# A change to a kernel

A Trainium2 kernel in Tile for eight cores. Each change is traced through the code before it is run; then its result is given, and at the end why.

## The inputs

From the reference program:

~~~python
kernel_name = 'mk_xattn_ffn_d1_seqx_r8_de2672'
~~~

The reference program's inputs, by name, type and shape, before any split over the cores:

~~~text
x: bfloat16 [32, 64, 256]
ctx_1024: bfloat16 [32, 64, 128]
fside_BxSx2_0: bfloat16 [32, 64, 2]
L0_xattn_Wq: bfloat16 [256, 256]
L0_xattn_Wkv: bfloat16 [128, 512]
L0_xattn_Wout: bfloat16 [256, 256]
L0_xattn_bout: bfloat16 [256]
L0_ffn_gamma: bfloat16 [256]
L0_ffn_beta: bfloat16 [256]
L0_ffn_mu: bfloat16 [256, 16, 128]
L0_ffn_scale: bfloat16 [1]
L0_ffn_W1: bfloat16 [16, 256, 64]
L0_ffn_b1: bfloat16 [16, 64]
L0_ffn_W2: bfloat16 [16, 64, 256]
L0_ffn_b2: bfloat16 [16, 256]
~~~

## The kernel

This version passes the check below.

~~~python
import math
from contextlib import ExitStack
import concourse.bass as bass
from concourse import mybir
from concourse.masks import make_identity
FP = mybir.dt.float32
BF = mybir.dt.bfloat16
ACT = mybir.ActivationFunctionType
ALU = mybir.AluOpType
AX = mybir.AxisListType
CORES = ("core_a", "core_b", "hbm")
SCALE = 1.0 / math.sqrt(8.0)
MAGIC = 1.5 * 2.0**23
def input_shard_spec():
    return {
        "x": (CORES, None, None),
        "ctx_1024": (CORES, None, None),
        "fside_BxSx2_0": (CORES, None, None),
    }
def kernel(tc, ins, outs):
    nc = tc.nc
    out = outs[0][:, :, :]
    ins = {n: h[(slice(None),) * len(h.shape)] for n, h in ins.items()}
    with ExitStack() as es:
        es.enter_context(nc.allow_low_precision(reason="bf16 operands"))
        es.enter_context(nc.allow_non_contiguous_dma(reason="small vectors"))
        sb = es.enter_context(tc.sbuf_pool(name="sb", bufs=1))
        ps = es.enter_context(tc.psum_pool(name="ps", bufs=1))
        def T(shape, dt, name):
            return sb.tile(shape, dt, name=name)
        def PA(shape, dt=FP, name="pa"):
            return ps.tile(shape, dt, name=name, tag="a", bufs=4)
        def PB(shape, dt=FP, name="pb"):
            return ps.tile(shape, dt, name=name, tag="b", bufs=2)
        every = T([128, 2, 8, 256], BF, "every")
        osb = T([128, 2, 256], BF, "osb")
        ccx = es.enter_context(
            tc.collective(replica_groups=[list(range(8))], shared_outs=[every[:]], sems=2)
        )
        es.enter_context(tc.manual_schedule())
        def load(name, shape, src):
            tl = T(shape, BF, name)
            nc.sync.dma_start(out=tl[:], in_=src)
            return tl
        x = load("x", [128, 2, 256], ins["x"].flatten().rearrange("(t p d) -> p t d", p=128, d=256))
        posr = load("posr", [128, 2, 2], ins["fside_BxSx2_0"].flatten().rearrange("(t q p) -> q t p", t=2, p=2))
        ctx = load("ctx", [128, 2, 128], ins["ctx_1024"].flatten().rearrange("(t p d) -> p t d", p=128, d=128))
        wkv = load("wkv", [128, 512], ins["L0_xattn_Wkv"])
        wq = load("wq", [128, 2, 256], ins["L0_xattn_Wq"].rearrange("(k p) n -> p k n", p=128))
        muv = ins["L0_ffn_mu"].rearrange("(k p) e s -> p k (e s)", p=128)
        mu = [load(f"mu{c}", [128, 2, 1024], muv[:, :, 1024 * c:1024 * c + 1024]) for c in range(2)]
        wo = T([128, 2, 256], BF, "wo")
        wov = ins["L0_xattn_Wout"].rearrange("(pr hp d) n -> hp pr d n", hp=2, d=8)
        for hp in range(2):
            nc.sync.dma_start(out=wo[:, hp, :], in_=wov[hp])
        bout = load("bout", [1, 256], ins["L0_xattn_bout"].unsqueeze(0))
        scl = load("scl", [128, 1], ins["L0_ffn_scale"].unsqueeze(0).to_broadcast([128, 1]))
        gam = load("gam", [128, 2], ins["L0_ffn_gamma"].rearrange("(k p) -> p k", p=128))
        bet = load("bet", [128, 2], ins["L0_ffn_beta"].rearrange("(k p) -> p k", p=128))
        b1 = load("b1", [1, 1024], ins["L0_ffn_b1"].flatten().unsqueeze(0))
        w1v = ins["L0_ffn_W1"].rearrange("e (k p) h -> k p e h", p=128)
        w1 = [load(f"w1{k}", [128, 16, 64], w1v[k]) for k in range(2)]
        b2 = load("b2", [16, 256], ins["L0_ffn_b2"])
        w2 = load("w2", [128, 8, 256], ins["L0_ffn_W2"].rearrange("(pr two) h d -> (two h) pr d", two=2))
        nc.scalar.preload_act_table_set("trig_and_small")
        ident = T([128, 128], BF, "ident")
        make_identity(nc, ident[:])
        ones = T([128, 512], BF, "ones")
        nc.vector.memset(ones[:], 1.0)
        eps = T([128, 3], FP, "eps")
        nc.vector.memset(eps[:, 2:3], -0.5)
        nc.vector.memset(eps[:, 0:1], 1e-30)
        nc.vector.memset(eps[:, 1:2], 10.0 * math.log(2.0))
        fcon = T([128, 2, 2, 2], FP, "fcon")
        for h in range(2):
            f = (1.0, 0.01)[h] / (2.0 * math.pi)
            nc.vector.memset(fcon[:, 1, h, 0:1], -f)
            nc.vector.memset(fcon[:, 1, h, 1:2], f)
            nc.vector.memset(fcon[:, 0, h, :], f)
        fil = PA([128, 512], name="fil")
        for _ in range(7):
            nc.tensor.matmul(fil[:], lhsT=ones[:, 0:128], rhs=ones[:], start=True, stop=True)
        vbf = T([128, 1152], BF, "vb")
        nc.vector.memset(vbf[:].bitcast(FP), 0.0)
        vb = vbf[:].rearrange("p (t h b d) -> p t h b d", t=2, h=32, b=2)
        for b in range(2):
            nc.vector.memset(vb[64 * b:64 * b + 64, :, :, b, 8], 1.0)
        mask = T([128, 4], FP, "mask")
        nc.vector.tensor_reduce(
            out=mask[:], in_=ident[:].rearrange("p (g h d) -> p h g d", g=4, h=4, d=8), axis=AX.XY, op=ALU.add
        )
        mask4 = T([128, 4, 64], BF, "mask4")
        nc.vector.tensor_copy(mask4[:], mask[:].unsqueeze(2).to_broadcast([128, 4, 64]))
        ysb = T([128, 2, 16, 65], BF, "ysb")
        nc.gpsimd.memset(ysb[:, :, :, 64], 1.0)
        st = T([128, 2, 6], FP, "st")
        mv = T([128, 2, 2], FP, "mv")
        rs = T([128, 2], FP, "rs")
        u = T([128, 2, 4, 4], FP, "u")
        kk = T([128, 2, 4, 4], FP, "kk")
        def norm1(t):
            nc.vector.bn_stats(st[:, t], x[:, t])
            nc.vector.bn_aggr(mv[:, t], st[:, t])
            nc.vector.tensor_scalar(rs[:, t:t + 1], mv[:, t, 1:2], 1e-5, None, op0=ALU.add)
            nc.gpsimd.tensor_tensor(rs[:, t:t + 1], rs[:, t:t + 1], eps[:, 2:3], op=ALU.pow)
        norm1(0)
        nc.vector.tensor_tensor(
            u[:], posr[:].rearrange("q t p -> q (t p)").unsqueeze(1).unsqueeze(3).to_broadcast([128, 2, 4, 4]),
            fcon[:].rearrange("q c h m -> q c (h m)").unsqueeze(2).to_broadcast([128, 2, 4, 4]), op=ALU.mult,
        )
        nc.vector.tensor_scalar(u[:, 0], u[:, 0], 0.25, None, op0=ALU.add)
        nc.vector.tensor_scalar(kk[:], u[:], MAGIC, MAGIC, op0=ALU.add, op1=ALU.subtract)
        nc.vector.tensor_tensor(u[:], u[:], kk[:], op=ALU.subtract)
        norm1(1)
        th = T([128, 2, 2, 16, 8], BF, "th")
        for t in range(2):
            nc.scalar.activation(
                th[:, t],
                u[:, :, 2 * t:2 * t + 2].rearrange("q c p j -> q c (p j)").unsqueeze(2).to_broadcast([128, 2, 16, 8]),
                ACT.Sin, scale=2.0 * math.pi,
            )
        nc.scalar.preload_act_table_set("natural_log_exp_and_others")
        wks = T([128, 256], BF, "wks")
        wv = wkv[:, 0:256].rearrange("p (n m) -> p n m", m=2)
        nc.gpsimd.tensor_copy(wks[:].rearrange("p (n m) -> p n m", m=2), wv[:, :, ::-1])
        wqs = T([128, 2, 256], BF, "wqs")
        wv = wq[:].rearrange("p k (n m) -> p k n m", m=2)
        nc.gpsimd.tensor_copy(wqs[:].rearrange("p k (n m) -> p k n m", m=2), wv[:, :, :, ::-1])
        ctp = PA([128, 256], BF, name="ctp")
        for t in range(2):
            nc.tensor.transpose(ctp[:, 128 * t:128 * t + 128], ctx[:, t], ident[:])
        ctT = T([128, 256], BF, "ctT")
        nc.vector.tensor_copy(ctT[:], ctp[:])
        xn = T([128, 2, 256], BF, "xn")
        xtp = PB([128, 2, 2, 128], BF, name="xtp")
        xnT = T([128, 2, 2, 128], BF, "xnT")
        tabp = PB([128, 2, 2, 128], BF, name="tabp")
        tab = T([128, 2, 2, 128], BF, "tab")
        def norm_x(t):
            nc.vector.tensor_scalar(xn[:, t], x[:, t], mv[:, t, 0:1], rs[:, t:t + 1], op0=ALU.subtract, op1=ALU.mult)
        def table(t, eng):
            for c in range(2):
                nc.tensor.transpose(tabp[:, t, c], th[:, t, c].rearrange("p r d -> p (r d)"), ident[:])
            eng(tab[:, t], tabp[:, t])
        def flip_x(t, eng):
            for k in range(2):
                nc.tensor.transpose(xtp[:, t, k], xn[:, t, 128 * k:128 * k + 128], ident[:])
            eng(xnT[:, t], xtp[:, t])
        def k_proj(t):
            kp = PA([128, 2, 2, 128], name="kp")
            for c in range(2):
                for hf in range(2):
                    nc.tensor.matmul(
                        kp[:, c, hf], lhsT=(wkv, wks)[c][:, 128 * hf:128 * hf + 128],
                        rhs=ctT[:, 128 * t:128 * t + 128], start=True, stop=True,
                    )
            return kp
        def q_proj(t):
            qp = PA([128, 2, 2, 128], name="qp")
            for c in range(2):
                for hf in range(2):
                    for k in range(2):
                        nc.tensor.matmul(
                            qp[:, c, hf], lhsT=(wq, wqs)[c][:, k, 128 * hf:128 * hf + 128], rhs=xnT[:, t, k],
                            start=k == 0, stop=k == 1,
                        )
            return qp
        def rope(raw, t, name):
            ab = T([128, 2, 2, 128], BF, f"{name}ab{t}")
            r = T([128, 2, 128], BF, f"{name}r{t}")
            if t:
                rb = T([128, 2, 2, 128], BF, f"{name}raw{t}")
                nc.scalar.copy(rb[:], raw[:])
                raw = rb
            nc.vector.tensor_tensor(
                ab[:], raw[:], tab[:, t].unsqueeze(2).to_broadcast([128, 2, 2, 128]), op=ALU.mult
            )
            nc.vector.tensor_tensor(r[:], ab[:, 0], ab[:, 1], op=ALU.add)
            return r
        def spread(t):
            qbd = T([128, 4, 4, 64], BF, f"qbd{t}")
            nc.vector.tensor_tensor(
                qbd[:], qrs[t][:].rearrange("p f (b q) -> p (f b) q", b=2).unsqueeze(2).to_broadcast([128, 4, 4, 64]),
                mask4[:].unsqueeze(1).to_broadcast([128, 4, 4, 64]), op=ALU.mult,
            )
            return qbd
        rzs, krs, qrs, qbds = [None] * 2, [None] * 2, [None] * 2, [None] * 2
        norm_x(0)
        table(0, nc.vector.tensor_copy)
        kp0 = k_proj(0)
        flip_x(0, nc.vector.tensor_copy)
        norm_x(1)
        krs[0] = rope(kp0, 0, "k")
        table(1, nc.scalar.copy)
        qp0 = q_proj(0)
        flip_x(1, nc.scalar.copy)
        kp1 = k_proj(1)
        qp1 = q_proj(1)
        vp = PB([128, 2, 256], name="vp")
        for t in range(2):
            nc.tensor.matmul(vp[:, t], lhsT=ctT[:, 128 * t:128 * t + 128], rhs=wkv[:, 256:512], start=True, stop=True)
        qrs[0] = rope(qp0, 0, "q")
        qbds[0] = spread(0)
        krs[1] = rope(kp1, 1, "k")
        qrs[1] = rope(qp1, 1, "q")
        for b in range(2):
            sl = slice(64 * b, 64 * b + 64)
            nc.scalar.copy(
                vb[sl, :, :, b, 0:8].rearrange("p t h d -> p (t h) d"),
                vp[sl].rearrange("p t (h d) -> p (t h) d", d=8),
            )
        qbds[1] = spread(1)
        sclf = T([128, 1], FP, "sclf")
        nc.gpsimd.tensor_copy(sclf[:], scl[:])
        gb = T([128, 2, 2], FP, "gb")
        nc.gpsimd.tensor_scalar(gb[:, 0], gam[:], (1.0 + 1e-5) ** -0.5, 0.0, op0=ALU.mult, op1=ALU.add)
        nc.gpsimd.tensor_copy(gb[:, 1], bet[:])
        x1 = T([128, 2, 256], FP, "x1")
        xh = T([128, 2, 256], BF, "xh")
        lnT = T([128, 2, 2, 128], BF, "lnT")
        nT = T([128, 2, 2, 128], BF, "nT")
        st2 = T([128, 2, 6], FP, "st2")
        mv2 = T([128, 2, 2], FP, "mv2")
        rs2 = T([128, 2], FP, "rs2")
        pts = [T([128, 4, 2, 4, 64], BF, f"pt{t}") for t in range(2)]
        rzs = [T([128, 16, 2], FP, f"rz{t}") for t in range(2)]
        ats = [T([128, 2, 16, 8], BF, f"at{t}") for t in range(2)]
        atTs = [T([128, 2, 2, 64], BF, f"atT{t}") for t in range(2)]
        sqs = [T([128, 2, 128], BF, f"sq{t}") for t in range(2)]
        rns = [T([128, 128], FP, f"rn{t}") for t in range(2)]
        rnbs = [T([128, 128], BF, f"rnb{t}") for t in range(2)]
        def score(t, g):
            s = PA([128, 2, 256], name="s")
            gs = slice(32 * g, 32 * g + 32)
            for hf in range(2):
                for bb in range(2):
                    nc.tensor.matmul(
                        s[64 * bb:64 * bb + 64, hf], lhsT=krs[t][gs, hf, 64 * bb:64 * bb + 64],
                        rhs=qbds[t][gs, 2 * hf + bb].rearrange("p h q -> p (h q)"), start=True, stop=True,
                    )
            nc.scalar.activation(pts[t][:, g].rearrange("p f h q -> p f (h q)"), s[:], ACT.Exp, scale=SCALE)
        def residual(t):
            big = PB([128, 1024], name="avop")
            nc.tensor.matmul(big[:, 512:768], lhsT=ones[0:1, 0:128], rhs=bout[:], start=True, stop=False)
            nc.tensor.matmul(big[:, 512:768], lhsT=ident[:], rhs=x[:, t], start=False, stop=False)
            return big
        def weigh(t, g, big):
            av = big[:, 0:288].rearrange("p (r c) -> p r c", c=18)
            for pr in (2 * g, 2 * g + 1, 2 * g + 8, 2 * g + 9):
                for hp in range(2):
                    nc.tensor.matmul(
                        av[64 * hp:64 * hp + 64, pr],
                        lhsT=pts[t][:, g, pr // 8, 2 * (pr % 2) + hp],
                        rhs=vb[:, t, 2 * pr + hp].rearrange("p b d -> p (b d)"),
                        start=True, stop=True,
                    )
        def middle(t, big):
            av = big[:, 0:288].rearrange("p (r b d) -> p r b d", b=2, d=9)
            atp = big[:, 320:448].bitcast(BF).rearrange("p (b h q) -> p b h q", b=2, h=2)
            op = big[:, 512:768]
            nc.vector.reciprocal(rzs[t][:], av[:, :, :, 8])
            nc.vector.tensor_tensor(
                ats[t][:].rearrange("p b r d -> p r b d"), av[:, :, :, 0:8],
                rzs[t][:].unsqueeze(3).to_broadcast([128, 16, 2, 8]), op=ALU.mult,
            )
            for bb in range(2):
                nc.tensor.transpose(
                    atp[:, bb].rearrange("p h q -> p (h q)"), ats[t][:, bb].rearrange("p r d -> p (r d)"), ident[:]
                )
            yield
            nc.vector.tensor_copy(atTs[t][:].rearrange("p h b q -> p b h q"), atp)
            for hp in range(2):
                nc.tensor.matmul(
                    op, lhsT=atTs[t][:, hp].rearrange("p b q -> p (b q)"), rhs=wo[:, hp], start=False, stop=hp == 1
                )
            yield
            nc.vector.bn_stats(st2[:, t], op)
            nc.vector.bn_aggr(mv2[:, t], st2[:, t])
            nc.vector.tensor_scalar(rs2[:, t:t + 1], mv2[:, t, 1:2], 1e-10 / (1.0 + 1e-5), None, op0=ALU.add)
            nc.gpsimd.tensor_tensor(rs2[:, t:t + 1], rs2[:, t:t + 1], eps[:, 2:3], op=ALU.pow)
            yield
            nc.vector.tensor_scalar(xh[:, t], op, mv2[:, t, 0:1], rs2[:, t:t + 1], op0=ALU.subtract, op1=ALU.mult)
            nc.scalar.copy(x1[:, t], op)
            tp = PA([128, 2, 128], BF, name="tp")
            for k in range(2):
                nc.tensor.transpose(tp[:, k], xh[:, t, 128 * k:128 * k + 128], ident[:])
            yield
            nc.scalar.activation(lnT[:, t, 0], tp[:, 0], ACT.Identity, scale=gb[:, 0, 0:1], bias=gb[:, 1, 0:1])
            nc.vector.tensor_scalar(lnT[:, t, 1], tp[:, 1], gb[:, 0, 1:2], gb[:, 1, 1:2], op0=ALU.mult, op1=ALU.add)
            nc.vector.tensor_tensor(sqs[t][:], lnT[:, t], lnT[:, t], op=ALU.mult)
            ss = PA([128, 128], name="ss")
            for k in range(2):
                nc.tensor.matmul(ss[:], lhsT=ones[:, 0:128], rhs=sqs[t][:, k], start=k == 0, stop=k == 1)
            nc.scalar.activation(rns[t][:], ss[:], ACT.Ln, scale=2.0**20, bias=eps[:, 0:1])
            nc.scalar.activation(rnbs[t][:], rns[t][:], ACT.Exp, scale=-0.5, bias=eps[:, 1:2])
            yield
            nc.vector.scalar_tensor_tensor(
                nT[:, t], rnbs[t][:].unsqueeze(1).to_broadcast([128, 2, 128]), 1e12, lnT[:, t],
                op0=ALU.min, op1=ALU.mult,
            )
            yield
        def expert_in(t):
            yp = PB([128, 16, 64], name="yp")
            for c in range(2):
                o = yp[:, 8 * c:8 * c + 8].rearrange("p e h -> p (e h)")
                nc.tensor.matmul(o, lhsT=ones[0:1, 0:128], rhs=b1[:, 512 * c:512 * c + 512], start=True, stop=False)
                for k in range(2):
                    nc.tensor.matmul(
                        o, lhsT=lnT[:, t, k], rhs=w1[k][:, 8 * c:8 * c + 8].rearrange("p e h -> p (e h)"),
                        start=False, stop=k == 1,
                    )
            nc.scalar.copy(ysb[:, t, :, 0:64], yp[:])
        musq = [T([128, 2, 1024], BF, f"musq{c}") for c in range(2)]
        mun = T([128, 2, 2048], BF, "mun")
        rmus = [T([128, 8], FP, f"rmu{c}") for c in range(2)]
        rmubs = [T([128, 8], BF, f"rmub{c}") for c in range(2)]
        for c in range(2):
            nc.gpsimd.tensor_tensor(musq[c][:], mu[c][:], mu[c][:], op=ALU.mult)
        def mu_norms(c):
            mss = PA([128, 8], name="mss")
            for j in range(8):
                for k in range(2):
                    nc.tensor.matmul(
                        mss[:, j:j + 1], lhsT=musq[c][:, k, 128 * j:128 * j + 128], rhs=ones[:, 0:1],
                        start=k == 0, stop=k == 1,
                    )
            nc.scalar.activation(rmus[c][:], mss[:], ACT.Ln, scale=2.0**20, bias=eps[:, 0:1])
            nc.scalar.activation(rmus[c][:], rmus[c][:], ACT.Exp, scale=-0.5, bias=eps[:, 1:2])
            nc.vector.tensor_scalar(rmubs[c][:], rmus[c][:], 1e12, sclf[:], op0=ALU.min, op1=ALU.mult)
        def mu_scale(c):
            rb = PA([128, 8, 128], BF, name="rb")
            for j in range(8):
                nc.tensor.transpose(rb[:, j], rmubs[c][:, j:j + 1].to_broadcast([128, 128]), ident[:])
            for k in range(2):
                nc.vector.tensor_tensor(
                    mun[:, k, 1024 * c:1024 * c + 1024], mu[c][:, k], rb[:].rearrange("p a b -> p (a b)"), op=ALU.mult
                )
        cc = T([128, 2, 16, 128], BF, "cc")
        dd = T([128, 2, 16, 128], BF, "dd")
        hn = T([128, 2, 16, 2, 64], BF, "hn")
        hh = T([128, 2, 16, 2, 64], BF, "hh")
        HG = ((0, 6), (6, 12), (12, 16))
        rzh = [[T([128, 2, e1 - e0], FP, f"rzh{t}{e0}") for e0, e1 in HG] for t in range(2)]
        dzb = [T([128, 16], BF, f"dzb{t}") for t in range(2)]
        rcs = [T([128, 2], FP, f"rc{t}") for t in range(2)]
        zTs = [T([16, 128], BF, f"zT{t}") for t in range(2)]
        def logits(t, c):
            lp = PA([128, 4, 128], name="lp")
            for j in range(4):
                e = 4 * c + j
                for k in range(2):
                    nc.tensor.matmul(
                        lp[:, j], lhsT=mun[:, k, 128 * e:128 * e + 128], rhs=nT[:, t, k], start=k == 0, stop=k == 1
                    )
            return lp
        def soft(t, c):
            nc.scalar.activation(cc[:, t, 4 * c:4 * c + 4], logits(t, c)[:], ACT.Exp)
        def flip(t, c):
            dp = PA([128, 8, 128], BF, name="dp")
            for j in range(8):
                nc.tensor.transpose(dp[:, j], cc[:, t, 8 * c + j], ident[:])
            nc.vector.tensor_copy(dd[:, t, 8 * c:8 * c + 8], dp[:])
        def hidden(t, g):
            e0, e1 = HG[g]
            n = e1 - e0
            hp = PB([128, 2, 512], name="hp")
            hv = hp[:, :, 0:65 * n].rearrange("p b (e h) -> p b e h", e=n)
            for e in range(e0, e1):
                for bb in range(2):
                    bs = slice(64 * bb, 64 * bb + 64)
                    nc.tensor.matmul(hv[:, bb, e - e0], lhsT=dd[bs, t, e], rhs=ysb[bs, t, e], start=True, stop=True)
            rz = rzh[t][g]
            nc.vector.reciprocal(rz[:], hv[:, :, :, 64])
            nc.vector.tensor_tensor(
                hn[:, t, e0:e1].rearrange("p e b h -> p b e h"), hv[:, :, :, 0:64],
                rz[:].unsqueeze(3).to_broadcast([128, 2, n, 64]), op=ALU.mult,
            )
        def zsum(t):
            zp = PA([128, 16], name="zp")
            for e in range(16):
                nc.tensor.matmul(zp[:, e:e + 1], lhsT=cc[:, t, e], rhs=ones[:, 0:1], start=True, stop=True)
            nc.vector.tensor_copy(dzb[t][:], zp[:])
            nc.vector.tensor_reduce(out=rcs[t][:, 0:1], in_=zp[:], axis=AX.X, op=ALU.add)
            nc.vector.reciprocal(rcs[t][:, 1:2], rcs[t][:, 0:1])
            ztp = PA([16, 128], BF, name="ztp")
            nc.tensor.transpose(ztp[:], dzb[t][:], ident[:])
            nc.vector.tensor_copy(zTs[t][:], ztp[:])
        def gelu(t, g):
            sl = slice(*HG[g])
            nc.scalar.activation(hh[:, t, sl], hn[:, t, sl], ACT.Gelu)
        def mix(t):
            gp = PB([128, 8, 128], name="gp")
            gs = T([128, 8, 128], BF, f"gs{t}")
            fp = PA([128, 256], name="fp")
            nc.tensor.matmul(fp[:], lhsT=zTs[t][:], rhs=b2[:], start=True, stop=False)
            def expand(e0, e1):
                for e in range(e0, e1):
                    for bb in range(2):
                        o = 64 * (e % 2)
                        nc.tensor.matmul(
                            gp[o:o + 64, e // 2, 64 * bb:64 * bb + 64], lhsT=hh[:, t, e, bb],
                            rhs=cc[:, t, e, 64 * bb:64 * bb + 64], start=True, stop=True,
                        )
            def fold(r0, r1):
                for r in range(r0, r1):
                    nc.tensor.matmul(fp[:], lhsT=gs[:, r], rhs=w2[:, r], start=False, stop=r == 7)
            expand(0, 8)
            nc.vector.tensor_copy(gs[:, 0:4], gp[:, 0:4])
            expand(8, 16)
            nc.vector.tensor_copy(gs[:, 4:8], gp[:, 4:8])
            fold(0, 4)
            fold(4, 8)
            nc.vector.scalar_tensor_tensor(osb[:, t], fp[:], rcs[t][:, 1:2], x1[:, t], op0=ALU.mult, op1=ALU.add)
        def send(t):
            inc = ccx.remote_dma_broadcast_einops(
                every[:, t], osb[:, t], remote_sem=ccx.sems[t], repeat="R p f -> S p R f"
            )
            ccx.wait_inc(ccx.sems[t], inc, acquire=[every[:, t]])
            nc.sync.dma_start(
                out=out.flatten().rearrange("(r t p d) -> t p r d", t=2, p=128, d=256)[t], in_=every[:, t]
            )
        ok = T([128, 65], BF, "ok")
        clip = T([128, 2, 32], FP, "clip")
        clis = T([128, 1], FP, "clis")
        cnt = T([1, 1], FP, "cnt")
        bad = T([1, 1], mybir.dt.int32, "bad")
        def guard(t):
            r = rzs[t][:].rearrange("p a b -> p (a b)")
            nc.gpsimd.tensor_scalar(clip[:, t], r, 1e-30, 1e25, op0=ALU.max, op1=ALU.min)
            nc.vector.tensor_tensor(ok[:, 32 * t:32 * t + 32], clip[:, t], r, op=ALU.is_equal)
        def verdict():
            okp = PA([1, 65], name="okp")
            nc.tensor.matmul(okp[:], lhsT=ones[:, 0:1], rhs=ok[:], start=True, stop=True)
            nc.vector.tensor_reduce(out=cnt[:], in_=okp[:], axis=AX.X, op=ALU.add)
            nc.vector.tensor_scalar(bad[:], cnt[:], 128.0 * 65 - 0.5, None, op0=ALU.is_lt)
        pb = T([128, 4, 2, 64], BF, "pb")
        pd = T([128, 4, 2, 64], FP, "pd")
        pm = T([128, 4, 2], FP, "pm")
        cm = T([128, 6], FP, "cm")
        cs = T([128, 4, 512], BF, "cs")
        def slow_score(t, g):
            gs = slice(32 * g, 32 * g + 32)
            s = PA([128, 4, 2, 64], name="ws")
            for j in range(4):
                hf, h2 = j // 2, j % 2
                for bb in range(2):
                    nc.tensor.matmul(
                        s[:, j, bb], lhsT=qbds[t][gs, 2 * hf + bb, 2 * h2:2 * h2 + 2].rearrange("p h q -> p (h q)"),
                        rhs=krs[t][gs, hf, 64 * bb:64 * bb + 64], start=True, stop=True,
                    )
            nc.vector.tensor_reduce(out=pm[:], in_=s[:], axis=AX.X, op=ALU.max)
            nc.vector.tensor_tensor(
                pd[:], s[:], pm[:].unsqueeze(3).to_broadcast([128, 4, 2, 64]), op=ALU.subtract
            )
            nc.scalar.activation(pb[:], pd[:], ACT.Exp, scale=SCALE)
            wp = PA([128, 4, 128], BF, name="wp")
            for j in range(4):
                nc.tensor.transpose(wp[:, j], pb[:, j].rearrange("p b k -> p (b k)"), ident[:])
            nc.vector.tensor_copy(pts[t][:, g].rearrange("p f (a h) q -> p (f a) (h q)", a=2), wp[:])
        def slow_soft(t, c):
            lp = logits(t, c)
            lv = lp[:].rearrange("p e (b q) -> p e b q", b=2)
            nc.vector.tensor_reduce(out=pm[:], in_=lv, axis=AX.X, op=ALU.max)
            nc.vector.tensor_tensor(pd[:], lv, pm[:].unsqueeze(3).to_broadcast([128, 4, 2, 64]), op=ALU.subtract)
            nc.scalar.activation(
                cc[:, t, 4 * c:4 * c + 4].rearrange("p e (b q) -> p e b q", b=2), pd[:], ACT.Exp
            )
        def slow_combine(t):
            ls = [PA([128, 512], name="lt") for _ in range(4)]
            for c in range(4):
                for k in range(2):
                    nc.tensor.matmul(
                        ls[c][:], lhsT=nT[:, t, k], rhs=mun[:, k, 512 * c:512 * c + 512], start=k == 0, stop=k == 1
                    )
                nc.vector.tensor_reduce(out=cm[:, c:c + 1], in_=ls[c][:], axis=AX.X, op=ALU.max)
            nc.vector.tensor_reduce(out=cm[:, 4:5], in_=cm[:, 0:4], axis=AX.X, op=ALU.max)
            nc.vector.tensor_scalar(cm[:, 5:6], cm[:, 4:5], -1.0, None, op0=ALU.mult)
            for c in range(4):
                nc.scalar.activation(cs[:, c], ls[c][:], ACT.Exp, bias=cm[:, 5:6])
            for c in range(4):
                wp = PA([128, 4, 128], BF, name="wc")
                for j in range(4):
                    nc.tensor.transpose(wp[:, j], cs[:, c, 128 * j:128 * j + 128], ident[:])
                nc.vector.tensor_copy(cc[:, t, 4 * c:4 * c + 4], wp[:])
        def slow(t):
            for g in range(4):
                slow_score(t, g)
            big = residual(t)
            for g in range(4):
                weigh(t, g, big)
            for _ in middle(t, big):
                pass
            expert_in(t)
            for c in range(4):
                slow_soft(t, c)
            for c in range(2):
                flip(t, c)
            for g in range(3):
                hidden(t, g)
            slow_combine(t)
            zsum(t)
        nc.vector.tensor_scalar(clis[:], sclf[:], -40.0, 40.0, op0=ALU.max, op1=ALU.min)
        nc.vector.tensor_tensor(ok[:, 64:65], clis[:], sclf[:], op=ALU.is_equal)
        for g in range(4):
            score(0, g)
        big0 = residual(0)
        weigh(0, 0, big0)
        weigh(0, 1, big0)
        for g in range(3):
            score(1, g)
        weigh(0, 2, big0)
        weigh(0, 3, big0)
        score(1, 3)
        m0 = middle(0, big0)
        next(m0)
        next(m0)
        big1 = residual(1)
        m1 = middle(1, big1)
        for g in range(4):
            weigh(1, g, big1)
        next(m0)
        mu_norms(0)
        next(m1)
        next(m0)
        mu_scale(0)
        next(m1)
        next(m0)
        expert_in(0)
        next(m1)
        mu_norms(1)
        next(m0)
        guard(0)
        guard(1)
        next(m1)
        mu_scale(1)
        soft(0, 0)
        soft(0, 1)
        next(m1)
        flip(0, 0)
        soft(0, 2)
        soft(0, 3)
        expert_in(1)
        next(m1)
        flip(0, 1)
        verdict()
        soft(1, 0)
        hidden(0, 0)
        soft(1, 1)
        hidden(0, 1)
        flip(1, 0)
        soft(1, 2)
        hidden(0, 2)
        soft(1, 3)
        zsum(0)
        flip(1, 1)
        flag = nc.values_load(bad[:], min_val=0, max_val=1)
        for g in range(3):
            hidden(1, g)
        zsum(1)
        with tc.If(flag > 0):
            slow(0)
            slow(1)
        for t in range(2):
            for g in range(3):
                gelu(t, g)
        mix(0)
        send(0)
        mix(1)
        send(1)
~~~

## The check

Each version is built for the chip and then run in the instruction-level simulator with its race detector on. The run must end, and the outputs must be finite and agree with the reference within bounds. A version can fail by a data race, a semaphore race, a deadlock, NaN or inf, wrong values, a read of memory that it has not written, or a refusal by the build. The simulator fills memory that was never written with NaN and refuses most reads of bytes that still belong to an earlier tile. Tile gives a tile its slot at its first write; tiles of one tag take their slots in the order in which the code first writes them, while other ready work may be reordered; a deadlock over slots is found when the kernel is built. The race detector takes semaphore waits and drains, with what follows from them, as order. Queue order serves between TensorE's matmuls and transposes, except in the row-tile case below; on another engine it does not order a compute instruction's write after an earlier compute instruction's read, whatever the distance. It also counts as data races, when nothing orders them, two engines on one PSUM bank and 32-partition quadrant, reads included; two matmuls from different row tiles of one tiling mode into one bank and quadrant; and two Pool instructions in which different Q7 cores both read or both write the same 16 partitions, the cores being counted from each operand's start partition. A wait on an engine's compute instruction covers its earlier compute instructions. Most reads of SBUF or PSUM bytes last written under another tensor's name are refused, padding included.

## Change 1, to the kernel above

~~~diff
--- before.py
+++ after.py
@@ -42,8 +42,8 @@
             tl = T(shape, BF, name)
             nc.sync.dma_start(out=tl[:], in_=src)
             return tl
+        posr = load("posr", [128, 2, 2], ins["fside_BxSx2_0"].flatten().rearrange("(t q p) -> q t p", t=2, p=2))
         x = load("x", [128, 2, 256], ins["x"].flatten().rearrange("(t p d) -> p t d", p=128, d=256))
-        posr = load("posr", [128, 2, 2], ins["fside_BxSx2_0"].flatten().rearrange("(t q p) -> q t p", t=2, p=2))
         ctx = load("ctx", [128, 2, 128], ins["ctx_1024"].flatten().rearrange("(t p d) -> p t d", p=128, d=128))
         wkv = load("wkv", [128, 512], ins["L0_xattn_Wkv"])
         wq = load("wq", [128, 2, 256], ins["L0_xattn_Wq"].rearrange("(k p) n -> p k n", p=128))
@@ -67,7 +67,8 @@
         make_identity(nc, ident[:])
         ones = T([128, 512], BF, "ones")
         nc.vector.memset(ones[:], 1.0)
-        eps = T([128, 3], FP, "eps")
+        eps = T([128, 4], FP, "eps")
+        nc.vector.memset(eps[:, 3:4], 1e-10)
         nc.vector.memset(eps[:, 2:3], -0.5)
         nc.vector.memset(eps[:, 0:1], 1e-30)
         nc.vector.memset(eps[:, 1:2], 10.0 * math.log(2.0))
@@ -103,7 +104,6 @@
             nc.vector.bn_aggr(mv[:, t], st[:, t])
             nc.vector.tensor_scalar(rs[:, t:t + 1], mv[:, t, 1:2], 1e-5, None, op0=ALU.add)
             nc.gpsimd.tensor_tensor(rs[:, t:t + 1], rs[:, t:t + 1], eps[:, 2:3], op=ALU.pow)
-        norm1(0)
         nc.vector.tensor_tensor(
             u[:], posr[:].rearrange("q t p -> q (t p)").unsqueeze(1).unsqueeze(3).to_broadcast([128, 2, 4, 4]),
             fcon[:].rearrange("q c h m -> q c (h m)").unsqueeze(2).to_broadcast([128, 2, 4, 4]), op=ALU.mult,
@@ -111,7 +111,7 @@
         nc.vector.tensor_scalar(u[:, 0], u[:, 0], 0.25, None, op0=ALU.add)
         nc.vector.tensor_scalar(kk[:], u[:], MAGIC, MAGIC, op0=ALU.add, op1=ALU.subtract)
         nc.vector.tensor_tensor(u[:], u[:], kk[:], op=ALU.subtract)
-        norm1(1)
+        norm1(0)
         th = T([128, 2, 2, 16, 8], BF, "th")
         for t in range(2):
             nc.scalar.activation(
@@ -126,11 +126,13 @@
         wqs = T([128, 2, 256], BF, "wqs")
         wv = wq[:].rearrange("p k (n m) -> p k n m", m=2)
         nc.gpsimd.tensor_copy(wqs[:].rearrange("p k (n m) -> p k n m", m=2), wv[:, :, :, ::-1])
-        ctp = PA([128, 256], BF, name="ctp")
-        for t in range(2):
-            nc.tensor.transpose(ctp[:, 128 * t:128 * t + 128], ctx[:, t], ident[:])
+        norm1(1)
         ctT = T([128, 256], BF, "ctT")
-        nc.vector.tensor_copy(ctT[:], ctp[:])
+        def flip_ctx():
+            ctp = PA([128, 256], BF, name="ctp")
+            for t in range(2):
+                nc.tensor.transpose(ctp[:, 128 * t:128 * t + 128], ctx[:, t], ident[:])
+            nc.vector.tensor_copy(ctT[:], ctp[:])
         xn = T([128, 2, 256], BF, "xn")
         xtp = PB([128, 2, 2, 128], BF, name="xtp")
         xnT = T([128, 2, 2, 128], BF, "xnT")
@@ -185,12 +187,16 @@
             )
             return qbd
         rzs, krs, qrs, qbds = [None] * 2, [None] * 2, [None] * 2, [None] * 2
+        def warm(ap, n):
+            for _ in range(n):
+                nc.tensor.matmul(ap, lhsT=ones[:, 0:128], rhs=ones[:, 0:ap.shape[-1]], start=True, stop=True)
+        table(0, nc.vector.tensor_copy)
+        flip_ctx()
         norm_x(0)
-        table(0, nc.vector.tensor_copy)
         kp0 = k_proj(0)
         flip_x(0, nc.vector.tensor_copy)
+        krs[0] = rope(kp0, 0, "k")
         norm_x(1)
-        krs[0] = rope(kp0, 0, "k")
         table(1, nc.scalar.copy)
         qp0 = q_proj(0)
         flip_x(1, nc.scalar.copy)
@@ -210,10 +216,12 @@
                 vp[sl].rearrange("p t (h d) -> p (t h) d", d=8),
             )
         qbds[1] = spread(1)
+        musq = [T([128, 2, 1024], BF, f"musq{c}") for c in range(2)]
+        nc.gpsimd.tensor_tensor(musq[0][:], mu[0][:], mu[0][:], op=ALU.mult)
         sclf = T([128, 1], FP, "sclf")
         nc.gpsimd.tensor_copy(sclf[:], scl[:])
         gb = T([128, 2, 2], FP, "gb")
-        nc.gpsimd.tensor_scalar(gb[:, 0], gam[:], (1.0 + 1e-5) ** -0.5, 0.0, op0=ALU.mult, op1=ALU.add)
+        nc.gpsimd.tensor_copy(gb[:, 0], gam[:])
         nc.gpsimd.tensor_copy(gb[:, 1], bet[:])
         x1 = T([128, 2, 256], FP, "x1")
         xh = T([128, 2, 256], BF, "xh")
@@ -276,11 +284,10 @@
             yield
             nc.vector.bn_stats(st2[:, t], op)
             nc.vector.bn_aggr(mv2[:, t], st2[:, t])
-            nc.vector.tensor_scalar(rs2[:, t:t + 1], mv2[:, t, 1:2], 1e-10 / (1.0 + 1e-5), None, op0=ALU.add)
-            nc.gpsimd.tensor_tensor(rs2[:, t:t + 1], rs2[:, t:t + 1], eps[:, 2:3], op=ALU.pow)
+            nc.scalar.activation(rs2[:, t:t + 1], mv2[:, t, 1:2], ACT.Ln, bias=eps[:, 3:4], scale=1.0 + 1e-5)
+            nc.scalar.activation(rs2[:, t:t + 1], rs2[:, t:t + 1], ACT.Exp, scale=-0.5)
             yield
             nc.vector.tensor_scalar(xh[:, t], op, mv2[:, t, 0:1], rs2[:, t:t + 1], op0=ALU.subtract, op1=ALU.mult)
-            nc.scalar.copy(x1[:, t], op)
             tp = PA([128, 2, 128], BF, name="tp")
             for k in range(2):
                 nc.tensor.transpose(tp[:, k], xh[:, t, 128 * k:128 * k + 128], ident[:])
@@ -298,6 +305,7 @@
                 nT[:, t], rnbs[t][:].unsqueeze(1).to_broadcast([128, 2, 128]), 1e12, lnT[:, t],
                 op0=ALU.min, op1=ALU.mult,
             )
+            nc.scalar.copy(x1[:, t], op)
             yield
         def expert_in(t):
             yp = PB([128, 16, 64], name="yp")
@@ -310,12 +318,10 @@
                         start=False, stop=k == 1,
                     )
             nc.scalar.copy(ysb[:, t, :, 0:64], yp[:])
-        musq = [T([128, 2, 1024], BF, f"musq{c}") for c in range(2)]
         mun = T([128, 2, 2048], BF, "mun")
         rmus = [T([128, 8], FP, f"rmu{c}") for c in range(2)]
         rmubs = [T([128, 8], BF, f"rmub{c}") for c in range(2)]
-        for c in range(2):
-            nc.gpsimd.tensor_tensor(musq[c][:], mu[c][:], mu[c][:], op=ALU.mult)
+        nc.gpsimd.tensor_tensor(musq[1][:], mu[1][:], mu[1][:], op=ALU.mult)
         def mu_norms(c):
             mss = PA([128, 8], name="mss")
             for j in range(8):
@@ -331,10 +337,13 @@
             rb = PA([128, 8, 128], BF, name="rb")
             for j in range(8):
                 nc.tensor.transpose(rb[:, j], rmubs[c][:, j:j + 1].to_broadcast([128, 128]), ident[:])
-            for k in range(2):
-                nc.vector.tensor_tensor(
-                    mun[:, k, 1024 * c:1024 * c + 1024], mu[c][:, k], rb[:].rearrange("p a b -> p (a b)"), op=ALU.mult
-                )
+            for i in range(2):
+                for k in range(2):
+                    nc.vector.tensor_tensor(
+                        mun[:, k, 1024 * c + 512 * i:1024 * c + 512 * i + 512], mu[c][:, k, 512 * i:512 * i + 512],
+                        rb[:, 4 * i:4 * i + 4].rearrange("p a b -> p (a b)"), op=ALU.mult,
+                    )
+                yield
         cc = T([128, 2, 16, 128], BF, "cc")
         dd = T([128, 2, 16, 128], BF, "dd")
         hn = T([128, 2, 16, 2, 64], BF, "hn")
@@ -512,57 +521,67 @@
         weigh(0, 3, big0)
         score(1, 3)
         m0 = middle(0, big0)
-        next(m0)
-        next(m0)
         big1 = residual(1)
         m1 = middle(1, big1)
-        for g in range(4):
-            weigh(1, g, big1)
         next(m0)
+        warm(big1[:, 0:288], 2)
+        weigh(1, 0, big1)
+        weigh(1, 1, big1)
+        next(m0)
+        weigh(1, 2, big1)
+        weigh(1, 3, big1)
         mu_norms(0)
         next(m1)
         next(m0)
-        mu_scale(0)
+        s0 = mu_scale(0)
+        next(s0)
         next(m1)
         next(m0)
+        next(m1)
+        next(s0, None)
+        next(m0)
         expert_in(0)
+        mu_norms(1)
         next(m1)
-        mu_norms(1)
         next(m0)
-        guard(0)
-        guard(1)
-        next(m1)
-        mu_scale(1)
+        s1 = mu_scale(1)
         soft(0, 0)
         soft(0, 1)
+        next(s1)
         next(m1)
+        next(s1, None)
         flip(0, 0)
         soft(0, 2)
         soft(0, 3)
+        next(m1)
         expert_in(1)
-        next(m1)
         flip(0, 1)
+        hidden(0, 0)
+        guard(0)
+        guard(1)
         verdict()
         soft(1, 0)
-        hidden(0, 0)
+        hidden(0, 1)
         soft(1, 1)
-        hidden(0, 1)
+        hidden(0, 2)
         flip(1, 0)
         soft(1, 2)
-        hidden(0, 2)
+        zsum(0)
         soft(1, 3)
-        zsum(0)
+        flag = nc.values_load(bad[:], min_val=0, max_val=1)
+        with tc.If(flag > 0):
+            slow(0)
+        for g in range(3):
+            gelu(0, g)
+        hidden(1, 0)
         flip(1, 1)
-        flag = nc.values_load(bad[:], min_val=0, max_val=1)
-        for g in range(3):
-            hidden(1, g)
+        hidden(1, 1)
+        hidden(1, 2)
         zsum(1)
         with tc.If(flag > 0):
-            slow(0)
             slow(1)
-        for t in range(2):
-            for g in range(3):
-                gelu(t, g)
+        for g in range(3):
+            gelu(1, g)
         mix(0)
         send(0)
         mix(1)
~~~

### Trace

1. Hunks in diff order.
 - `posr` is loaded before `x`.
 - `eps` grows to [128,4], with column 3 set to 1e-10.
 - `norm1(0)` moves behind the `u` chain, and `norm1(1)` behind the gpsimd swaps.
 - The `ctp` transposes become `flip_ctx()` (tag a).
 - `warm` is new. `table(0)` now comes before `flip_ctx`, and `krs[0]` before `norm_x(1)`.
 - `musq` is created earlier, and `gb[:, 0]` becomes a plain copy.
 - `rs2` comes from Ln and Exp on ScalarE.
 - The `x1` copy moves from stage 4 to stage 6 of `middle` (tag b held longer).
 - `mu_scale` becomes a generator that holds `rb` (tag a).
 - The driver order changes. The `If` splits into `slow(0)` and `slow(1)`, with `gelu(0,...)` between them.

2. Front end. Each load writes its own named tile, so the swap only alters queue order.
 `table(0)` reads `th` and `ident`, both written above it. Tag b's first writes are still `tabp`, `xtp`, `vp`. Tag a's are still `fil`, `ctp`, `kp0`, `qp0`, `kp1`, `qp1`.
 `ctT` is written by `flip_ctx()`, which is called before `k_proj(0)`. `norm_x(0)` follows `norm1(0)`, and `norm_x(1)` follows `norm1(1)`.
 The Pool `pow` operands start at partition 0, so core k keeps its own partitions. `eps[:, 2:3]` is still written.

3. Is the arithmetic of `rs2` unchanged? Before, the gain was gamma·(1+1e-5)^-0.5 times (var + 1e-10/(1+1e-5))^-0.5, whose product is gamma·((1+1e-5)·var + 1e-10)^-0.5.
 Now Ln takes `scale=1.0 + 1e-5, bias=eps[:, 3:4]`, and Exp with scale -0.5 gives ((1+1e-5)·var + 1e-10)^-0.5. `gb[:, 0]` is gamma alone, so the product is identical.
 Ln's argument is at least 1e-10, so no NaN arises. The Trainium skill's ScalarE page puts exp and ln together in `natural_log_exp_and_others`, the set already preloaded. Exp's error, up to some hundred ULP, is far below bf16 rounding.

4. `warm(big1[:, 0:288], 2)`. `ap.shape[-1]` is 288, so rhs is `ones[:, 0:288]` and the output is 128 × 288 fp32, or 1152 bytes in big1's first bank.
 Does its `start=True` harm the open group in `big1[:, 512:768]`? That group begins at byte 2048, the second bank. The Trainium skill's PSUM page limits the clear to the bank of the output, so the residual sum survives.
 `weigh(1, ...)` then overwrites all of 0:288: g=0 gives pr 0,1,8,9 and g=3 gives 6,7,14,15, sixteen pairs in all, each with `start=True`. Both kinds of matmul contract over 128 rows, so there are no different row tiles, and PE queue order serves.

5. Count of `middle` stages. There are six yields.
 m0: 1 before `warm`, 2 after `weigh(1,1)`, 3 after `mu_norms(0)`, 4 after `next(s0)`, 5 after `next(s0, None)`, 6 after `mu_norms(1)`.
 m1: 1 after `mu_norms(0)`, 2 after `next(s0)`, 3 after m0's stage 4, 4 after `mu_norms(1)`, 5 after `next(s1)`, 6 before `expert_in(1)`.
 m1's stage 1 reads `av` after all four `weigh(1, g)`. No call exceeds six yields.

6. `mu_scale`. The first `next` makes the eight transposes and the i=0 products; the second makes the i=1 products and stops at the second yield. Both are called for s0 and s1.
 For c=1, i=1 the columns are 1536 to 2047, within 2048. `soft(0,0)` and `soft(0,1)` read `mun` columns 0 to 1023, complete after s0. `soft(0,2)` reads from 1024, after s1.
 Tag a while `rb` is held: in s0 it overlaps `tp` of t=0. In s1 it overlaps `tp` of t=1 and the two `lp` tiles, which gives four; `ss` of t=1 then waits for an `lp` whose Exp reader precedes it. That closes.

7. Tag b has two slots of 4 KiB. Their owners in order are `big0`, `big1`, `yp0`, `yp1`, `hp`...
 `yp0` is first written in `expert_in(0)`, called after m0's stage 5, and it needs `big0` back. `big0`'s last reader is now `nc.scalar.copy(x1[:, t], op)` in stage 6, written later in the code than `expert_in(0)`. Before the change that copy stood in stage 4.
 Is this a cycle? In strict code order on ScalarE it would be one: the `ysb` copy waits on the `yp0` matmuls, which wait on the `x1` copy queued behind the `ysb` copy.

8. Testing that against the stated scheduling rule: slots are given at first write, tags keep their first-write order, and other ready work may be reordered.
 The `x1` copy needs only the finished `op`, and no data from `yp0` or `ysb`. `mu_norms(1)`, m1's stage 4 and m0's stage 6 between them use tag a or no new PSUM tile, and none reads `ysb[0]`. So they are ready while `yp0` lacks a slot; the `x1` copy runs, `big0` is released and `yp0` takes its place.
 No data dependence closes the loop. What `tc.manual_schedule()` does to this freedom is not printed, so some risk stays.

9. `yp1` follows m1's stage 6 in code, where big1's `x1` copy stands. `hp` needs `yp0`, read by the `ysb` copy. These close in code order too.

10. Tail. `hidden(0,0)` reads experts 0 to 5, from `flip(0,0)`; `hidden(0,1)` reads 6 to 11, after `flip(0,1)`. `flip(1,0)` follows `soft(1,0)` and `soft(1,1)`. `hidden(1,0)` needs experts 0 to 5 only, while `hidden(1,1)` and `hidden(1,2)` follow `flip(1,1)`.
 `verdict()` follows both guards, and `ok[:, 64:65]` is written early. The `If` on `slow(0)` follows `zsum(0)` and precedes `gelu(0, g)`. `slow(1)` follows `zsum(1)` and precedes `gelu(1, g)`. The scratch tiles `pb`, `pd` and `pm` are tracked tiles.
 Gelu now precedes `slow(1)`'s Exp. The skill's ScalarE page says a back-end pass puts a load before every activation that needs one, which covers both paths.

11. PSUM neighbours. The late `x1` read of `op` is in big0's second bank, which nothing writes until release, and Tile serialises same-bank pairs of engines. The half reads of `rb` are by VectorE alone, after its transposes. `musq[0]` is written before `mu_norms(0)`, and `musq[1]` before `mu_norms(1)`.

12. Weighing. Arithmetic, indices and first writes hold. The riskiest new access is `yp0`'s first write into big0's slot, released by the `x1` copy that the code writes later; it closes because that copy is ready without `yp0` and ready work may move ahead. If manual scheduling forbade that, the build would report a deadlock. The forecast is a pass, with deadlock as the main alternative.

Verdict before the run: it passes the check (chance of passing: 64 in 100).

### Result

The version deadlocked.

~~~text
concourse.bass_interp.DeadlockException: Deadlock detected!
Tile yp_536 (needed by I-537, InstMatmult from kernel.py::314) is waiting for a slot of tag 'b' of pool 'ps' (bufs=2); all of that tag's slots are held by avop_373, avop_432.
If the tiles on a line above must be live at the same time, raise bufs= for their tag or give some of them another tag.
Core 0, ins I-538, InstMatmult from kernel.py::316 deadlocked waiting for instruction I-537, InstMatmult from kernel.py::314 to start in instruction I-538
Core 0, ins I-539, InstMatmult from kernel.py::316 deadlocked waiting for instruction I-538, InstMatmult from kernel.py::316 to start in instruction I-539
Core 0, ins I-540, InstMatmult from kernel.py::314 deadlocked waiting for instruction I-539, InstMatmult from kernel.py::316 to start in instruction I-540
Core 0, ins I-541, InstMatmult from kernel.py::316 deadlocked waiting for instruction I-539, InstMatmult from kernel.py::316 to start in instruction I-541
Core 0, ins I-541, InstMatmult from kernel.py::316 deadlocked waiting for instruction I-540, InstMatmult from kernel.py::314 to start in instruction I-541
Core 0, ins I-543, InstTensorCopy from kernel.py::320 deadlocked waiting for instruction I-542, InstMatmult from kernel.py::316 to complete in instruction I-543
Core 0, ins I-543, InstTensorCopy from kernel.py::320 deadlocked waiting for instruction I-539, InstMatmult from kernel.py::316 to complete in instruction I-543
Core 0, ins I-545, InstMatmult from kernel.py::329 deadlocked waiting for instruction I-542, InstMatmult from concourse/kernel
~~~

## Trying a fix

Step 7 found this fault: `yp_536` is `yp0` of `expert_in(0)`, and `avop_373` and `avop_432` are `big0` and `big1`. The relocated `x1` copy must precede `expert_in(0)` in code. The end of stage 5 supplies that and still follows the Ln and Exp.

~~~diff
--- before.py
+++ after.py
@@ -301,4 +301,5 @@
             nc.scalar.activation(rns[t][:], ss[:], ACT.Ln, scale=2.0**20, bias=eps[:, 0:1])
             nc.scalar.activation(rnbs[t][:], rns[t][:], ACT.Exp, scale=-0.5, bias=eps[:, 1:2])
+            nc.scalar.copy(x1[:, t], op)
             yield
             nc.vector.scalar_tensor_tensor(
@@ -306,5 +307,4 @@
                 op0=ALU.min, op1=ALU.mult,
             )
-            nc.scalar.copy(x1[:, t], op)
             yield
         def expert_in(t):
~~~

`big0` now has its last reader before `yp0` is first written, and `big1` before `yp1`, so tag b closes in code order. Tag a also closes in that order: `rb` of s1 is live with `tp` of t=1 and then `ss`, within four slots. The copy adds no new bank sharing. The remaining risk is a fault in the split `If` or the reordered tail that the deadlock hid. Chance of passing: 87 in 100.

The patched version passed the check.

The run confirms that, with the copy in stage 5, both tag-`b` waits close and that the split `If` and the reordered tail pass on the paths that the run executed; the patched version was not run on a chip. The patch cures the fault. It gives up the copy's place in stage 6, but keeps it behind the Ln and Exp. Another place to mend, untested, is the driver: `m0`'s last `next(m0)` ahead of `expert_in(0)`.

## Why change 1 failed

The deciding rule comes from the code and the message. Under `es.enter_context(tc.manual_schedule())` the later copy was not brought forward past the blocked work on its engine, and a tile's slot is free only after its last reader. Before the change the copy stood in stage 4 of `middle`, ahead of `expert_in(0)`, and that protected these lines.

On a chip. The build stops while the instructions are being ordered, so no program exists and nothing reaches a chip.

The trace in hindsight. Step 7 found the exact cycle. Step 8 then closed it wrongly: "the `x1` copy runs, `big0` is released and `yp0` takes its place". It assumed that ready ScalarE work may pass an earlier blocked instruction.

The rule it leaned on says only that other ready work "may be reordered". That permits a reordering and promises none. Step 8 mentioned `tc.manual_schedule()` and then set it aside as unprinted behaviour. Step 12 named the right risk but repeated the false closure, "it closes because that copy is ready without `yp0`": the copy's data was ready, but its place on ScalarE was behind the blocked `ysb` copy.

The message also counts against step 8's claim that `mu_norms(1)` was ready. I-545, a matmul placed after the `yp` group and likely from `mu_norms(1)`, is listed as waiting for I-542.

The stage counts in step 5 and step 9's order for `yp1` hold.

To carry over. When a change under `tc.manual_schedule()` moves a tile's last reader later, check in code order whether it still precedes the first write of the tile that needs its slot. If it does not, look for a cycle: the order deadlocks when the reader stands on its own engine behind work that waits for that write, or otherwise depends on such work. A cycle found that way should not be dismissed by assuming that the scheduler will move the reader ahead of a blocked instruction on the same engine.
